# A change to a kernel

A Trainium2 kernel in raw Bass. Each change is traced through the code before it is run; then its result is given, and at the end why.

## The inputs

From the reference program:

~~~python
kernel_name = 'mk_xattn_ffn_d1_seqx_r4_6466b8'
~~~

The reference program's inputs, by name, type and shape:

~~~text
x: float32 [16, 128, 512]
ctx_2048: float32 [16, 128, 512]
L0_xattn_Wq: float32 [512, 512]
L0_xattn_Wk: float32 [128, 512]
L0_xattn_Wv: float32 [128, 512]
L0_xattn_Wfc: float32 [512, 512]
L0_xattn_bfc: float32 [512]
L0_ffn_w_gating: float32 [2, 512, 2048]
L0_ffn_w_linear: float32 [2048, 512]
~~~

## The kernel

This version passes the check below. Parts that the changes do not touch are left out, as marked.

~~~python
from contextlib import ExitStack
import concourse.bass as bass
from concourse import mybir
F32 = mybir.dt.float32
F32R = mybir.dt.float32r
F16 = mybir.dt.float16
BF16 = mybir.dt.bfloat16
FP8 = mybir.dt.float8e4
ALU = mybir.AluOpType
ACT = mybir.ActivationFunctionType
AX_X = mybir.AxisListType.X
AX_XY = mybir.AxisListType.XY
P = 128
D = 512
KT = D // P
BATCHES = 16
SEQ = 128
NB = 2
TOK = NB * SEQ
NP = BATCHES // NB
RING = 4 * NB
HEADS, GROUPS, HD = 32, 8, 16
HPG = HEADS // GROUPS
PAIRS = GROUPS // 2
HIDDEN = 2048
HT = HIDDEN // P
EPS = 1e-5
FP8_MAX = 240.0
QUARTER = HD ** -0.5
TILES = NB * GROUPS
LAG = 3
PBUF = LAG + 1
P32BUF = 3
VPARTS = 3
VW = VPARTS * HD + 1
UHEADS = 2 * HPG
USES = HEADS // UHEADS
SUMS = NB * USES
CHUNK = 1024
MAX_ROWS = 2
SROWS = 96
SGROUPS = HPG
NSG = NB * SGROUPS
UH = 4
UPB = HT // UH
W_KV, W_Q, W_FC, W_GATE, W_LIN = 0, 1, 3, 5, 5 + HT
CHUNKS = W_LIN + HT // 2
STAGES = 3
W_PLACE = ["q0", "q1", "q2", "st0", "st1", "p0", "p1", "st2", "x4", "x6", "g0", "g1"]
W_AHEAD, W_FREE = 2, len(W_PLACE)
W_PLACE += ["st0", "st1", "st2", "x4", "x6", "g0", "g1", "st0", "st1"]
W_PLACE += [("st2", "x6", "st0", "st1")[n % 4] for n in range(CHUNKS - W_LIN)]
W_DVE = [8, 10, 12, 14, 16, 18, 20] + list(range(W_LIN, CHUNKS, 2))
W_CLAMPED = [c for c in range(W_GATE, CHUNKS) if c not in W_DVE]
CLAMP_SLOTS = ((2, 5, 8, 10, 12, 14, 16), (3, 5, 8, 11))
DVE_SLOTS = ((3, 5, 7, 9, 11, 13, 15), (3, 5, 8, 11))
W_PARTS = (1, 1, 1, 1, 1)
WARM = 28
SLOTS = TILES + LAG + 1
# ... lines 60 to 70 stand in the diff
           False: dict(turn=0, project=(4, 5, 6, 7), residual=8, rstd=8, norm=9, turn2=13)}
def up_batches(p):
    if p < 0:
        return []
    got = [b for b in (NB * p - 1, NB * p) if b >= 0]
    return got + [NB * p + 1] if p == NP - 1 else got
def down_slots(p):
    got = up_batches(p - 1)
    return list(zip((0, GROUPS + 1) if len(got) > 1 else (GROUPS + 1,), got))
def units_through(p):
    return UPB * sum(len(up_batches(r)) for r in range(p + 1))
# ... lines 82 to 88 stand in the diff
    seq = [(("X", 0, 0), "G0"), (("X", 0, 1), "G1"), (("K", 0), "A0"), (("V", 0), "A1"),
           (("Q", 0, 0), "T0"), (("Q", 0, 1), "T1")]
    for g, name in enumerate("OAGO"):
        seq += pair(("S", 0, 0, g), name)
    seq += [(("M", 0, 0), "T0")]
    for g, name in enumerate("AGAG"):
        seq += pair(("S", 0, 1, g), name)
    for p in range(NP):
        q = p + 1
        if q < NP:
            seq += [(("K", q), "A0"), (("V", q), "A1")]
        seq += [(("M", p, 1), "A0")]
        if q < NP:
            seq += [(("X", q, 0), "A1"), (("X", q, 1), "A0"), (("Q", q, 0), "A1"), (("Q", q, 1), "A0")]
            for i in range(NB):
                for g in range(SGROUPS):
                    seq += pair(("S", q, i, g), "T" if early_group(q, i, g) else "A")
# ... lines 106 to 112 left out
def xattn_ffn_kernel(nc, x_d, ctx_d, w_d, bfc_d, out_d):
    ctx = ExitStack()
    with ctx:
        def sb(name, shape, dt):
            return ctx.enter_context(nc.sbuf_tensor(name, shape, dt))
        def sem(name):
            return ctx.enter_context(nc.semaphore(name))
        wk = sb("wk", [P, 2, KT, P], F32R)
        wv = sb("wv", [P, KT, 2, P], F32R)
        wq = sb("wq", [P, 2, KT, D], F32R)
        wfc = sb("wfc", [P, 2, KT, D], F32R)
        wgate8 = sb("wgate8", [P, HT, KT, 2, P], FP8)
        wlin8 = sb("wlin8", [P, HT, D], FP8)
        bias = sb("bias", [P, D], F32)
# ... lines 127 to 133 left out
        xr = sb("xr", [P, RING, D], F32)
# ... lines 135 to 137 left out
        xn = sb("xn", [P, NB, D], F32)
# ... lines 139 to 144 left out
        vt = sb("vt", [P, 2, NB, GROUPS, VW], BF16)
# ... lines 146 to 156 left out
        ao = sb("ao", [P, NB, D], F32)
        aoT = sb("aoT", [P, 2, KT, P], F32R)
        xn2 = sb("xn2", [P, NB, D], FP8)
# ... lines 160 to 162 left out
        gate = sb("gate", [P, 2, UH * SEQ], BF16)
        ff = sb("ff", [P, 2, UH * SEQ], BF16)
        prod = sb("prod", [P, 2, UH * SEQ], BF16)
        act8 = sb("act8", [P, NB, HT, SEQ], FP8)
        bn1 = sb("bn1", [P, NB, 6], F32)
        mv1 = sb("mv1", [P, NB, 2], F32)
        var1 = sb("var1", [P, NB], F32)
        rstd1 = sb("rstd1", [P, NB], F32)
        bn2 = sb("bn2", [P, NB, 6], F32)
        mv2 = sb("mv2", [P, NB, 2], F32)
        var2 = sb("var2", [P, NB], F32)
        rstd2 = sb("rstd2", [P, NB], F32)
        pairs = {name: ctx.enter_context(nc.psum_tensor(f"banks_{name}", [P, 2, D], F32)) for name in "ATOG"}
        A, T, O, G = ([pairs[name][:, n, :] for n in range(2)] for name in "ATOG")
        bank_named = {f"{name}{n}": pair[n] for name, pair in (("A", A), ("T", T), ("O", O), ("G", G)) for n in range(2)}
        up_bank = [(G[0], G[1]), (O[0], O[1])]
        x_in = [sem(f"x_in{r}") for r in range(RING)]
        c_in = sem("c_in")
        w_in = {name: sem(f"w_in_{name}") for name in dict.fromkeys(W_PLACE)}
        b_in = sem("b_in")
        k_masked, k_stacked, k_masked_first = sem("k_masked"), sem("k_stacked"), sem("k_masked_first")
        q_stacked = [sem(f"q_stacked{h}") for h in range(PAIRS)]
        m_stacked = [sem(f"m_stacked{i}") for i in range(NB)]
        stored = [sem(f"stored{r}") for r in range(RING)]
        parity_ok, filled, consts, sel_in, zeroed, ident8_ok = (
            sem("parity_ok"), sem("filled"), sem("consts"), sem("sel_in"), sem("zeroed"), sem("ident8_ok"))
        w_hi, w_clamp, w_cast, w_conv = sem("w_hi"), sem("w_clamp"), sem("w_cast"), sem("w_conv")
        w_lo = [sem(f"w_lo{c}") for c in range(W_GATE)]
        wk_lo = sem("wk_lo")
        c_hi, c_lo = sem("c_hi"), sem("c_lo")
        stat1, mv1_ok, var1_ok, rstd1_ok, xn_ok = (
            sem("stat1"), sem("mv1_ok"), sem("var1_ok"), sem("rstd1_ok"), sem("xn_ok"))
        xT_done, xT_hi, xT_lo = sem("xT_done"), sem("xT_hi"), sem("xT_lo")
        k_done, k_hi, k_lo = sem("k_done"), sem("k_hi"), sem("k_lo")
        v_done, v_half, v_sum, v_hi, v_rest, v_mid, v_ok = (
# ... lines 198 to 203 stand in the diff
        aoT_done, aoT_hi, aoT_lo, fc_done = sem("aoT_done"), sem("aoT_hi"), sem("aoT_lo"), sem("fc_done")
        x1_ok, stat2, mv2_ok, var2_ok, rstd2_ok, xn2_ok, x2T_done, x2T_ok = (
            sem("x1_ok"), sem("stat2"), sem("mv2_ok"), sem("var2_ok"), sem("rstd2_ok"), sem("xn2_ok"),
            sem("x2T_done"), sem("x2T_ok"))
        gate_done, ff_done, ff_ok, gelu_ok, prod_ok, act_ok = (
            sem("gate_done"), sem("ff_done"), sem("ff_ok"), sem("gelu_ok"), sem("prod_ok"), sem("act_ok"))
        lin_done, out_ok = sem("lin_done"), sem("out_ok")
        def tok(i):
            return slice(i * SEQ, (i + 1) * SEQ)
        def chunk_place(c):
            name = W_PLACE[c]
            if name[0] == "s":
# ... lines 216 to 219 left out
            return xr[:, r:r + 2, :].rearrange("p b n -> p (b n)")
# ... lines 221 to 233 left out
        def bank_free(key):
# ... lines 235 to 238 left out
                return v_sum, q + 1
            if kind == "X":
                return xT_lo, NB * q + key[2] + 1
            if kind == "Q":
                return q_lo, 2 * q + key[2] + 1
            if kind == "S":
                return max_ok, NSG * q + SGROUPS * key[2] + key[3] + 1
            return mrow_ok, NB * q + key[2] + 1
        def bank_of(*key):
            return bank_named[BANK_AT[key]]
        def group_banks(q, i, g):
            return pairs[BANK_AT["S", q, i, g, 0][0]]
# ... lines 251 to 263 stand in the diff
            return G[0]
        block = ctx.enter_context(nc.Block())
        @block.sync
        def _(sp):
            def load_chunk(c):
                before = [e for e in range(c) if W_PLACE[e] == W_PLACE[c]]
                if before:
                    sp.wait_ge(*chunk_free(before[-1]))
                sp.dma_start(chunk_place(c), w_d[c]).then_inc(chunk_in(c)[0], 16)
            def load_x(q):
                for b in (NB * q, NB * q + 1):
                    r = b % RING
                    if b >= RING:
                        sp.wait_ge(stored[r], 16 * (b // RING))
                    elif f"x{r - r % 2}" in W_PLACE:
                        sp.wait_ge(*chunk_free(last_of(f"x{r - r % 2}")))
                    sp.dma_start(xr[:, r, :], x_d[b]).then_inc(x_in[r], 16)
# ... lines 281 to 284 left out
            def mask_k(q):
                sp.wait_ge(k_hi, 2 * (q + 1))
                sp.wait_ge(s_done, NSG * q)
# ... lines 288 to 290 left out
            def stack_k(q, hp):
                if hp == 0:
                    sp.wait_ge(k_lo, 2 * (q + 1))
                    if q >= 2:
                        sp.wait_ge(st_done, TILES * (q - 1))
                for slot, part in enumerate((0, 0, 1)):
                    sp.dma_start(ks[32 * slot:32 * slot + 32, q % 2, hp, :, :].bitcast(F32),
                                 khl[32 * hp:32 * hp + 32, part, :, :].bitcast(F32)).then_inc(k_stacked, 16)
            def stack_q(q, hp):
                if hp == (0 if q else PAIRS // 2):
                    sp.wait_ge(q_lo, 2 * (q + 1))
                    if q:
                        sp.wait_ge(st_done, TILES * q)
# ... lines 304 to 308 left out
                for slot, part in enumerate((0, 1, 0)):
                    sp.dma_start(qs[32 * slot:32 * slot + 32, hp, :, :].bitcast(F32),
                                 cq[32 * hp:32 * hp + 32, part, :, :].bitcast(F32)).then_inc(q_stacked[hp], 16)
# ... lines 312 to 316 left out
            def store(b):
                sp.wait_ge(out_ok, b + 1)
                sp.dma_start(out_d[b], xr[:, b % RING, :]).then_inc(stored[b % RING], 16)
# ... lines 320 to 337 left out
            for p in range(NP):
                q = p + 1
                downs = up_batches(p - 1)
# ... lines 341 to 374 left out
            for b in up_batches(NP - 1):
                store(b)
            for r in range(RING):
                sp.wait_ge(stored[r], 16 * (BATCHES // RING))
        @block.tensor
        def _(pe):
# ... lines 381 to 387 left out
            def warm_up():
                pe.wait_ge(consts, 1)
                for _ in range(WARM):
                    pe.transpose(O[1][:, 0:P], ident[:, :], ident[:, :])
# ... lines 392 to 402 left out
            def project_v(q, b):
# ... lines 404 to 408 left out
                for k in range(KT):
                    for part in (1, 0):
                        mm = pe.matmul(out, cx[:, part, k, tok(b)], wv[:, k, :, :].rearrange("p a n -> p (a n)"),
                                       start=k == 0 and part == 1, stop=k == KT - 1 and part == 0)
                if b == NB - 1:
                    mm.then_inc(v_done, 1)
            def turn_x(q, i):
                if q == 0 and i == 0:
                    pe.wait_ge(consts, 1)
                pe.wait_ge(xn_ok, NB * q + i + 1)
                take_bank("X", q, i)
                for k in range(KT):
                    mm = pe.transpose(bank_of("X", q, i)[:, k * P:(k + 1) * P], xn[:, i, k * P:(k + 1) * P], ident[:, :])
                mm.then_inc(xT_done, 1)
# ... lines 423 to 436 left out
            def scores(q, i, j):
# ... lines 438 to 441 left out
                if early_group(q, i, j):
                    pe.wait_ge(phi_ok, TILES * q)
# ... lines 444 to 451 left out
            def turn_max(q, i):
                pe.wait_ge(max_ok, NSG * q + SGROUPS * (i + 1))
# ... lines 454 to 457 left out
                elif q:
                    pe.wait_ge(phi_ok, TILES * q)
                pe.transpose(m_bank(q, i)[:, 0:P], mneg[:, i, :].bitcast(F32), ident[:, :]).then_inc(mT_done, 1)
            def scores_t(p, n):
# ... lines 462 to 470 left out
                if n >= 2:
                    pe.wait_ge(phi_ok, TILES * p + n - 1)
                elif p >= 2:
                    if n == 0:
                        pe.wait_ge(x2T_ok, NB * (p - 1) + 1)
                    else:
                        pe.wait_ge(x1_ok, NB * (p - 1) + 1)
                elif p == 1:
                    pe.wait_ge(phi_ok, TILES * p - 1 + n)
                rows = slice(0, SROWS + MAX_ROWS)
                pe.matmul(T[n % 2][:, :], ks[rows, p % 2, g // 2, g % 2, tok(i)], qs[rows, g // 2, :, tok(i)],
                          start=True, stop=True).then_inc(st_done, 1)
            def weigh_values(p, n):
# ... lines 484 to 487 left out
                if n % 2 == 0:
                    if m >= 2:
                        pe.wait_ge(ao_ok, SUMS * p + m - 1)
                    elif p:
                        pe.wait_ge(gelu_ok, units_through(p - 1))
                        pe.wait_ge(ff_ok, units_through(p - 1))
                pe.wait_ge(plo_ok, TILES * p + n + 1)
                for j in range(HPG):
                    c = (HPG * (n % 2) + j) * VW
                    out = O[m % 2][:, c:c + VW]
                    pe.matmul(out, plo[:, (TILES * p + n) % PBUF, j * SEQ:(j + 1) * SEQ], vt[:, p % 2, i, g, :],
                              start=True, stop=False)
                    mm = pe.matmul(out, phi[:, (TILES * p + n) % PBUF, j * SEQ:(j + 1) * SEQ], vt[:, p % 2, i, g, :],
                                   start=False, stop=True)
                mm.then_inc(pv_done, 1)
            def turn_out(b):
                p = b // NB
# ... lines 505 to 513 stand in the diff
                for k in range(KT):
                    mm = pe.transpose(chain_banks(b)[0][:, k * P:(k + 1) * P], ao[:, b % NB, k * P:(k + 1) * P], ident[:, :])
                mm.then_inc(aoT_done, 1)
            def project_out(b, lo, hi):
                if lo == 0:
                    if b == 0:
                        pe.wait_ge(*chunk_free(W_FC))
                        pe.wait_ge(*chunk_free(W_FC + 1))
                    if b == BATCHES - 1:
                        pe.wait_ge(x1_ok, b)
                    elif not chain_in_e(b):
                        pe.wait_ge(phi_ok, TILES * (b // NB + 1))
# ... lines 526 to 531 stand in the diff
                if hi == KT:
                    mm.then_inc(fc_done, 1)
            def turn_x2(b):
                if b == 0:
# ... lines 536 to 541 stand in the diff
                                   start=True, stop=True)
                mm.then_inc(x2T_done, 1)
            def up(p, k, part):
                b, v = up_batches(p)[k // UPB], k % UPB
                u = UPB * b + v
                out = up_bank[u % 2][part]
                if part == 0:
                    if b == 0:
                        for c in range(W_GATE + UH * v, W_GATE + UH * (v + 1)):
                            pe.wait_ge(*chunk_free(c))
                    if v == 0:
                        pe.wait_ge(x2T_ok, b + 1)
                if k >= 2:
                    pe.wait_ge(ff_ok if part else gelu_ok, u - 1)
                elif k == 1:
# ... lines 557 to 562 stand in the diff
                                       start=kk == 0, stop=kk == KT - 1)
                mm.then_inc(ff_done if part else gate_done, 1)
            def down(b, lo, hi):
                if lo == 0:
                    pe.wait_ge(act_ok, UPB * (b + 1))
                    if b == BATCHES - 1:
                        pe.wait_ge(out_ok, b - 1)
                    elif b >= BATCHES - 3:
                        pe.wait_ge(mrow_ok, BATCHES)
                    else:
                        if b % NB or b == 0:
                            pe.wait_ge(gelu_ok, units_through((b + 1) // NB) - 1)
# ... lines 575 to 608 left out
            for g in range(2, SGROUPS):
                scores(0, 0, g)
            turn_max(0, 0)
            for g in range(SGROUPS):
                scores(0, 1, g)
            for p in range(NP):
                first, q = p == 0, p + 1
                downs = down_slots(p)
                chain, c_b = CHAIN_E[first], max(0, NB * p - 1)
                early = 0
                for n in range(SLOTS):
                    if n < TILES:
# ... lines 621 to 626 stand in the diff
                        if at <= n < at + GROUPS:
                            down(b, 2 * (n - at), 2 * (n - at) + 2)
                    if q < NP:
                        prepare(q, n)
                    if n == S_MAX:
                        turn_max(p, 1)
                    for k in range(KT):
                        if n == chain["project"][k]:
                            project_out(c_b, k, k + 1)
                    if n == (chain["turn2"] if q < NP else LAST_TURN2):
                        turn_x2(c_b)
                    if q < NP:
                        for g in range(early, early + S_EARLY.get(n, 0)):
                            scores(q, 0, g)
                        early += S_EARLY.get(n, 0)
# ... lines 642 to 649 stand in the diff
                        turn_max(q, 0)
                    up(p, k, 0)
                    if p and k == 1:
                        project_out(c_b, 0, KT)
                    if p and k == 3:
                        turn_x2(c_b)
                    for g in range(early, early + S_UNITS[ups][k]):
                        scores(q, *divmod(g, SGROUPS))
                    early += S_UNITS[ups][k]
                    up(p, k, 1)
                    if first and k == M_UNIT_0:
                        turn_max(q, 0)
                    if p == NP - 1:
                        if k == 4:
                            project_out(c_b + 1, 0, KT)
                        if k == 7:
                            turn_x2(c_b + 1)
                            down(c_b - 1, 0, HT)
            down(BATCHES - 2, 0, HT)
            down(BATCHES - 1, 0, HT)
        @block.scalar
        def _(act):
# ... lines 672 to 678 left out
            def chunk_cast(c):
                act.wait_ge(w_clamp, W_CLAMPED.index(c) + 1)
                act.activation(chunk_fp8(c), chunk_place(c), ACT.Copy, saturate=False).then_inc(w_cast, 1)
# ... lines 682 to 710 left out
            def xT_high(q, i):
                act.wait_ge(xT_done, NB * q + i + 1)
# ... lines 713 to 725 left out
            def weights(p, n):
                e = TILES * p + n
# ... lines 728 to 734 left out
                act.activation(p32[:, e % P32BUF, :], T[n % 2][:, :], ACT.Exp, scale=QUARTER).then_inc(p32_ok, 1)
                if e >= PBUF:
                    act.wait_ge(pv_done, e - PBUF + 1)
                act.activation(phi[:, e % PBUF, :], T[n % 2][:, :], ACT.Exp, scale=QUARTER).then_inc(phi_ok, 1)
            def out_hi(b):
                act.wait_ge(aoT_done, b + 1)
                if b:
                    act.wait_ge(fc_done, b)
                act.copy(aoT[:, 0, :, :], chain_banks(b)[0][:, :].rearrange("p (k n) -> p k n", k=KT)).then_inc(aoT_hi, 1)
            def x2_out(b):
                act.wait_ge(x2T_done, b + 1)
                if b >= NB:
                    act.wait_ge(ff_done, UPB * (b - 1))
                act.activation(x2T[:, b % NB, :, :], chain_banks(b)[2][:, :].rearrange("p (k n) -> p k n", k=KT), ACT.Copy,
                               saturate=False).then_inc(x2T_ok, 1)
            def gate_out(u):
                act.wait_ge(gate_done, u + 1)
                if u >= 2:
                    act.wait_ge(prod_ok, u - 1)
                act.activation(gate[:, u % 2, :], up_bank[u % 2][0][:, :], ACT.Gelu_apprx_tanh).then_inc(gelu_ok, 1)
            def ff_out(u):
                act.wait_ge(ff_done, u + 1)
                act.copy(ff[:, u % 2, :], up_bank[u % 2][1][:, :]).then_inc(ff_ok, 1)
# ... lines 758 to 761 left out
            def select_rows(b):
# ... lines 763 to 765 left out
                act.copy(ks[SROWS:P, b, :, :, :], sel.broadcast_to([P - SROWS, PAIRS, 2, TOK])).then_inc(sel_in, 1)
            def identity_fp8():
                act.activation(ident8[:, :], ident[:, :], ACT.Copy, saturate=False).then_inc(ident8_ok, 1)
# ... lines 769 to 780 left out
            def stack_first(hp):
# ... lines 782 to 786 left out
                for slot, part in enumerate((0, 1, 0)):
                    act.dma_start(qs[32 * slot:32 * slot + 32, hp, :, :].bitcast(F32),
                                  cq[32 * hp:32 * hp + 32, part, :, :].bitcast(F32)).then_inc(q_stacked[hp], 16)
# ... lines 790 to 819 left out
            clamped = list(W_CLAMPED[W_AHEAD:])
            for p in range(NP):
                first, q = p == 0, p + 1
                chain, c_b = CHAIN_E[first], max(0, NB * p - 1)
                for n in range(SLOTS):
                    if n < TILES:
                        weights(p, n)
                    if n == S_MAX:
                        max_rows(p, 1)
                    if first and n == SLOTS - 2:
                        select_rows(1)
                    if p < 2 and n - 2 in CLAMP_SLOTS[p]:
# ... lines 832 to 837 stand in the diff
                        if n == S_K[1]:
                            keys_hi(q)
                        if n == S_V[1]:
                            values_half(q)
                        if n == S_V[1] + 1:
                            values_hi(q)
                        for i in range(NB):
                            if n == S_X[i]:
                                xT_high(q, i)
                        if n == S_V[1] + 3:
                            values_mid(q)
                        for h in range(2):
                            if n == S_Q[first][4 * h + 3]:
                                queries_hi(q, h)
                    if n == TILES - 1:
                        gelu_table()
                ups = len(up_batches(p)) * UPB
# ... lines 855 to 862 stand in the diff
                        max_rows(q, 0)
                    gate_out(u)
                    if p and k == 3:
                        x2_out(c_b)
                    ff_out(u)
                    if first and k == M_UNIT_0:
                        max_rows(q, 0)
                    if p == NP - 1 and k == 7:
                        x2_out(c_b + 1)
                    if q + 1 < NP and k in (ups - 3, ups - 2):
                        context_hi(q + 1, k - ups + 3)
                if q < NP:
                    exp_table()
        @block.vector
        def _(dve):
            def low(dst, src, high):
                return dve.tensor_tensor(dst, src, high.bitcast(F32), ALU.subtract)
# ... lines 880 to 886 left out
                weight_lo(c, [(w[:, 1, rows, :], chunk_place(c).rearrange("p (k n) -> p k n", k=2), w[:, 0, rows, :])])
            def chunk(c):
                dve.wait_ge(*chunk_in(c))
                dve.tensor_scalar(chunk_fp8(c), chunk_place(c), FP8_MAX, -FP8_MAX, ALU.min, ALU.max,
                                  saturate=False).then_inc(w_conv, 1)
            def norm_stats(q):
                for i in range(NB):
                    b = NB * q + i
                    dve.wait_ge(x_in[b % RING], 16 * (b // RING + 1))
                    dve.bn_stats(bn1[:, i, :], xr[:, b % RING, :]).then_inc(stat1, 1)
                for i in range(NB):
                    dve.wait_ge(stat1, NB * q + i + 1)
# ... lines 899 to 908 stand in the diff
                rows = slice(2 * h, 2 * h + 2)
                dve.wait_ge(c_hi, 2 * q + h + 1)
                low(cx[:, 1, rows, :], cin[:, rows, :], cx[:, 0, rows, :]).then_inc(c_lo, 1)
            def keys_lo(q):
                dve.wait_ge(k_hi, 2 * (q + 1))
                for a in range(2):
                    dve.scalar_tensor_tensor(khl[:, 1, a, :], bank_of("K", q)[:, 0:TOK], parity[:, a:a + 1],
                                             khl[:, 0, a, :].bitcast(F32), ALU.mult, ALU.subtract).then_inc(k_lo, 1)
            def values_sum(q):
                dve.wait_ge(v_half, q + 1)
                dve.tensor_tensor(vsum[:, :, :], bank_of("V", q)[:, :].rearrange("p (b a n) -> p b a n", b=NB, a=2)[:, :, 0, :],
# ... lines 920 to 929 left out
            def maxima(q, i, j):
                dve.wait_ge(s_done, NSG * q + SGROUPS * i + j + 1)
# ... lines 932 to 934 left out
                dve.tensor_reduce(dst[:, :, :, j].rearrange("p a r -> p r a"),
                                  group_banks(q, i, j)[:, :, :].rearrange("p h (r a k) -> p (h r) a k", r=2, a=2),
                                  AX_X, ALU.max, negate=True).then_inc(max_ok, 1)
            def orec(b):
                return O[b][:, UHEADS * VW:UHEADS * VW + UHEADS].rearrange("p (h o) -> p h o", o=1)
            def sums(p, m):
                b = m % 2
                o = O[b][:, 0:UHEADS * VW].rearrange("p (h c) -> p h c", h=UHEADS)
                dve.wait_ge(pv_done, TILES * p + 2 * m + 2)
                dve.reciprocal(orec(b), o[:, :, VW - 1:VW]).then_inc(orec_ok, 1)
                dve.wait_ge(orec_ok, SUMS * p + m + 1)
                dve.tensor_reduce(osum[:, b, :].rearrange("p (h d) -> p h d", h=UHEADS),
                                  o[:, :, 0:VPARTS * HD].rearrange("p h (a d) -> p h d a", a=VPARTS),
                                  AX_X, ALU.add).then_inc(osum_ok, 1)
            def divide(p, m):
# ... lines 950 to 954 left out
                dve.tensor_tensor(ao[:, i, u * P:(u + 1) * P].rearrange("p (h d) -> p h d", h=UHEADS),
                                  osum[:, b, :].rearrange("p (h d) -> p h d", h=UHEADS),
                                  orec(b).broadcast_to([P, UHEADS, HD]),
                                  ALU.mult).then_inc(ao_ok, 1)
            def out_lo(b):
                dve.wait_ge(aoT_hi, b + 1)
                low(aoT[:, 1, :, :], chain_banks(b)[0][:, :].rearrange("p (k n) -> p k n", k=KT), aoT[:, 0, :, :]).then_inc(aoT_lo, 1)
            def residual(b):
                i = b % NB
                x1 = xr[:, b % RING, :]
                dve.wait_ge(xb_ok, b + 1)
                dve.wait_ge(fc_done, b + 1)
                dve.tensor_tensor(x1, x1, chain_banks(b)[1][:, :], ALU.add).then_inc(x1_ok, 1)
                dve.wait_ge(x1_ok, b + 1)
                dve.bn_stats(bn2[:, i, :], x1).then_inc(stat2, 1)
                dve.wait_ge(stat2, b + 1)
                dve.bn_aggr(mv2[:, i, :], bn2[:, i, :]).then_inc(mv2_ok, 1)
                dve.wait_ge(mv2_ok, b + 1)
                dve.tensor_scalar(var2[:, i:i + 1], mv2[:, i, 1:2], EPS, None, ALU.add).then_inc(var2_ok, 1)
            def norm2_apply(b):
                i = b % NB
                dve.wait_ge(rstd2_ok, b + 1)
                if b >= NB:
# ... lines 978 to 983 stand in the diff
                dve.tensor_tensor(prod[:, u % 2, :], gate[:, u % 2, :], ff[:, u % 2, :], ALU.mult).then_inc(prod_ok, 1)
            def act_fp8(u):
                b, v = divmod(u, UPB)
                if b >= NB and v == 0:
                    dve.wait_ge(lin_done, b - 1)
                dve.wait_ge(prod_ok, u + 1)
                dve.tensor_scalar(act8[:, b % NB, UH * v:UH * (v + 1), :].rearrange("p h n -> p (h n)"), prod[:, u % 2, :],
                                  FP8_MAX, -FP8_MAX, ALU.min, ALU.max, saturate=False).then_inc(act_ok, 1)
            def finish(b):
                x1 = xr[:, b % RING, :]
                dve.wait_ge(lin_done, b + 1)
# ... lines 995 to 1005 left out
            for i in range(NB):
                norm_apply(0, i)
# ... lines 1008 to 1022 left out
            for p in range(NP):
                first, q = p == 0, p + 1
                chain, c_b = CHAIN_E[first], max(0, NB * p - 1)
                downs = down_slots(p)
                early = 0
                for n in range(SLOTS + 1):
                    m, odd = divmod(n - LAG - 1, 2)
                    if q < NP and n < SLOTS:
                        for g in range(early, early + M_EARLY.get(n, 0)):
                            maxima(q, 0, g)
                        early += M_EARLY.get(n, 0)
                    for at, b in downs:
                        if n == at + GROUPS:
                            finish(b)
                    if odd and 0 <= m < SUMS:
# ... lines 1038 to 1047 stand in the diff
                        if n == S_K[1] + 1:
# ... lines 1049 to 1057 stand in the diff
                            if n == S_Q[first][4 * h + 3] + 1:
                                queries_lo(q, h)
                    if odd and 0 <= m < SUMS:
                        divide(p, m)
                    if p < 2 and n in DVE_SLOTS[p]:
# ... lines 1063 to 1072 stand in the diff
                        early = sum(S_EARLY.values())
                    if p and k == 2:
                        norm2_apply(c_b)
                    if p == NP - 1 and k == 5:
                        out_lo(c_b + 1)
                    for g in range(early, early + S_UNITS[ups][k]):
# ... lines 1079 to 1086 stand in the diff
                    if p == NP - 1 and k == 6:
                        residual(c_b + 1)
# ... lines 1089 to 1096 stand in the diff
        @block.gpsimd
        def _(pool):
            def norm_rstd(q):
                pool.wait_ge(var1_ok, q + 1)
                pool.tensor_tensor(rstd1[:, :], var1[:, :], half_neg[:, :], ALU.pow).then_inc(rstd1_ok, 1)
            def norm2_rstd(b):
                i = b % NB
                pool.wait_ge(var2_ok, b + 1)
                pool.tensor_tensor(rstd2[:, i:i + 1], var2[:, i:i + 1], half_neg[:, 0:1], ALU.pow).then_inc(rstd2_ok, 1)
            def context_lo(q, h):
                rows = slice(2 * h, 2 * h + 2)
                pool.wait_ge(c_hi, 2 * q + h + 1)
                pool.tensor_tensor(cx[:, 1, rows, :], cin[:, rows, :], cx[:, 0, rows, :].bitcast(F32), ALU.subtract).then_inc(c_lo, 1)
            def values_rest(q):
                pool.wait_ge(v_hi, q + 1)
                pool.tensor_tensor(vrest[:, :, :].rearrange("p b (g d) -> p b g d", g=GROUPS),
                                   vsum[:, :, :].rearrange("p b (g d) -> p b g d", g=GROUPS),
                                   vt[:, q % 2, :, :, 0:HD], ALU.subtract).then_inc(v_rest, 1)
            def values_low(q):
                pool.wait_ge(v_mid, q + 1)
                pool.tensor_tensor(vt[:, q % 2, :, :, 2 * HD:3 * HD], vrest[:, :, :].rearrange("p b (g d) -> p b g d", g=GROUPS),
                                   vt[:, q % 2, :, :, HD:2 * HD], ALU.subtract).then_inc(v_ok, 1)
            def weights_lo(p, n):
                e = TILES * p + n
                pool.wait_ge(phi_ok, e + 1)
                pool.tensor_tensor(plo[:, e % PBUF, :], p32[:, e % P32BUF, :], phi[:, e % PBUF, :],
                                   ALU.subtract).then_inc(plo_ok, 1)
            def add_bias(q, i):
                x1 = xr[:, (NB * q + i) % RING, :]
                if q == 0 and i == 0:
                    pool.wait_ge(b_in, 16)
                pool.wait_ge(xn_ok, NB * q + i + 1)
                pool.tensor_tensor(x1, x1, bias[:, :], ALU.add).then_inc(xb_ok, 1)
            def weight_low(c, dst, src, high):
                pool.wait_ge(w_hi, c + 1)
                pool.tensor_tensor(dst, src, high.bitcast(F32), ALU.subtract).then_inc(w_lo[c], 1)
# ... lines 1133 to 1144 stand in the diff
            pool.memset(ident[:, :], 0.0).then_inc(filled, 1)
            pool.memset(max_sel[:, :, :], 0.0).then_inc(filled, 1)
            pool.memset(half_neg[:, :], -0.5)
            pool.wait_ge(filled, 2)
            pool.affine_select(out=ident[:, :], in_=ident[:, :], compare_op=ALU.not_equal, fill=1.0, base=0,
                               pattern=[[-1, P]], channel_multiplier=1).then_inc(filled, 1)
            pool.wait_ge(filled, 3)
            rows = max_sel[SROWS:P, :, :]
            pool.affine_select(out=rows, in_=rows, compare_op=ALU.not_equal, fill=1.0, base=0,
                               pattern=[[-1, 2], [0, P]], channel_multiplier=1).then_inc(filled, 1)
            pool.wait_ge(filled, 4)
            pool.memset(mneg[:, :, :].bitcast(F32), 0.0).then_inc(consts, 1)
            pool.memset(vt[:, :, :, :, VW - 1:VW], 1.0)
# ... lines 1158 to 1162 left out
            for i in range(NB):
                add_bias(0, i)
# ... lines 1165 to 1170 left out
            for h in range(2):
                context_lo(1, h)
            clamped = list(W_CLAMPED[W_AHEAD:])
            for p in range(NP):
                first, q = p == 0, p + 1
                chain, c_b = CHAIN_E[first], max(0, NB * p - 1)
                for n in range(SLOTS):
                    if n < TILES:
                        weights_lo(p, n)
                    if q < NP:
                        if n == S_NORM:
                            norm_rstd(q)
                        if n == S_V[1] + 2:
                            values_rest(q)
                        if n == S_V[1] + 4:
# ... lines 1186 to 1209 stand in the diff
    import concourse.bacc as bacc
    from concourse.bass_utils import run_bass_kernel_spmd
    def host(name):
        return np.asarray(inputs[name])
    x = host("x")
    ctx = host("ctx_2048").reshape(NP, TOK, KT, P).transpose(0, 3, 2, 1)
    wk = host("L0_xattn_Wk").T.reshape(KT, P, P).transpose(1, 0, 2)
    wv = host("L0_xattn_Wv").T.reshape(KT, P, P).transpose(1, 0, 2)
    wq = host("L0_xattn_Wq").reshape(GROUPS, HPG, HD, KT, P).transpose(4, 3, 1, 0, 2)
    wfc = host("L0_xattn_Wfc").T.reshape(KT, P, D).transpose(1, 0, 2)
    gate = host("L0_ffn_w_gating").reshape(2, KT, P, HT, P).transpose(3, 2, 1, 0, 4)
    lin = host("L0_ffn_w_linear").reshape(HT // 2, 2, P, D).transpose(0, 2, 1, 3)
    w = np.concatenate([
# ... lines 1223 to 1225 left out
        gate.reshape(HT, P, CHUNK),
# ... lines 1227 to 1232 left out
    out = nc.dram_tensor("out", (BATCHES, SEQ, D), F32, kind="ExternalOutput").ap()
# ... lines 1234 to 1236 left out
~~~

## The check

Each version is built for the chip and then run in the instruction-level simulator with its race detector on. The run must end, and the outputs must be finite and agree with the reference within bounds. A version can fail by a data race, a semaphore race, a deadlock, NaN or inf, wrong values, a read of memory that it has not written, or a refusal by the build. The simulator fills memory that was never written with NaN and refuses most reads of bytes that still belong to an earlier tile. The race detector takes semaphore waits and drains, with what follows from them, as order. Queue order serves between TensorE's matmuls and transposes, except in the row-tile case below; on another engine it does not order a compute instruction's write after an earlier compute instruction's read, whatever the distance. It also counts as data races, when nothing orders them, two engines on one PSUM bank and 32-partition quadrant, reads included; two matmuls from different row tiles of one tiling mode into one bank and quadrant; and two Pool instructions in which different Q7 cores both read or both write the same 16 partitions, the cores being counted from each operand's start partition. A wait on an engine's compute instruction covers its earlier compute instructions. Most reads of SBUF or PSUM bytes last written under another tensor's name are refused, padding included.

## Change 1, to the kernel above

~~~diff
--- before.py
+++ after.py
@@ -60,11 +60,11 @@
 S_MAX = 3
 S_K, S_V, S_X = (0, 1), (2, 3), (5, 6)
 S_Q = {True: tuple(range(7, 15)), False: tuple(range(8, 16))}
-M_UNIT, M_UNIT_0 = 5 / 8, 2
+M_UNIT, M_UNIT_0 = 4 / 8, 2
 S_EARLY = {17: 1, 18: 1}
 M_EARLY = {18: 1}
 S_UNITS = {4: (2, 2, 1, 1), 8: (1, 1, 1, 1, 1, 1, 0, 0), 12: (0,) * 12}
-BIAS_SLOT = (5, 8)
+EVEN_TURN = 15
 S_NORM = 0
 LAST_TURN2 = 14
 CHAIN_E = {True: dict(turn=13, project=(14, 14, 15, 15), residual=16, rstd=16, norm=16, turn2=18),
@@ -82,7 +82,7 @@
 def chain_in_e(b):
     return b == 0 or (b % NB == 1 and b < BATCHES - 1)
 def early_group(q, i, g):
-    return q > 0 and i == 0 and g == 0
+    return q > 0 and i == 0 and g == 1
 def bank_sequence():
     def pair(key, name):
         return [(key + (side,), f"{name}{side}") for side in range(2)]
@@ -198,6 +198,7 @@
             sem("v_done"), sem("v_half"), sem("v_sum"), sem("v_hi"), sem("v_rest"), sem("v_mid"), sem("v_ok"))
         q_done, q_hi, q_lo = sem("q_done"), sem("q_hi"), sem("q_lo")
         xb_ok = sem("xb_ok")
+        root1_ok, root2_ok = sem("root1_ok"), sem("root2_ok")
         s_done, max_ok, mT_done, mrow_ok = sem("s_done"), sem("max_ok"), sem("mT_done"), sem("mrow_ok")
         st_done, p32_ok, phi_ok, plo_ok = sem("st_done"), sem("p32_ok"), sem("phi_ok"), sem("plo_ok")
         pv_done, orec_ok, osum_ok, ao_ok = sem("pv_done"), sem("orec_ok"), sem("osum_ok"), sem("ao_ok")
@@ -251,13 +252,15 @@
         def m_bank(q, i):
             return T[1] if q and i == 0 else bank_of("M", q, i)
         def early_done(q):
-            return NSG * q + 1
+            return NSG * q + 2
         def project_source(q, part):
             if q == 0:
                 return ks[:, 1, :, :, :].rearrange("p (u h) a n -> p u (h a) n", u=2)[:, part, :, :]
             return cx[:, part, :, :]
         def chain_banks(b):
-            return (G[1], G[1], G[1]) if chain_in_e(b) else (T[0], T[1], T[0])
+            if chain_in_e(b):
+                return G[1], G[1], G[1]
+            return (G[1] if b % NB == 0 else T[0]), T[1], T[0]
         def lin_bank(b):
             if b >= BATCHES - 3:
                 return A[b % 2]
@@ -505,9 +508,7 @@
                 if b == BATCHES - 1:
                     pe.wait_ge(x2T_ok, b)
                 elif not chain_in_e(b):
-                    pe.wait_ge(phi_ok, TILES * (p + 1) - 1)
-                    if p + 1 < NP:
-                        pe.wait_ge(max_ok, early_done(p + 1))
+                    pe.wait_ge(x2T_ok, b)
                 elif b:
                     pe.wait_ge(ff_ok, units_through(p) - 1)
                 pe.wait_ge(ao_ok, USES * (b + 1))
@@ -526,6 +527,8 @@
                         if b // NB + 1 < NP:
                             pe.wait_ge(max_ok, early_done(b // NB + 1))
                     pe.wait_ge(aoT_lo, b + 1)
+                    if chain_in_e(b) and b and b + 5 <= BATCHES:
+                        pe.wait_ge(xn_ok, b + 5)
                 for k in range(lo, hi):
                     mm = three(chain_banks(b)[1][:, :], [aoT[:, h, k, :] for h in range(2)],
                                [wfc[:, h, k, :] for h in range(2)], k == 0, k == KT - 1)
@@ -536,6 +539,10 @@
                     pe.wait_ge(ident8_ok, 1)
                 if chain_in_e(b):
                     pe.wait_ge(x1_ok, b + 1)
+                else:
+                    pe.wait_ge(phi_ok, TILES * (b // NB + 1) - 1)
+                    if b // NB + 1 < NP:
+                        pe.wait_ge(max_ok, early_done(b // NB + 1))
                 pe.wait_ge(xn2_ok, b + 1)
                 for k in range(KT):
                     mm = pe.matmul(chain_banks(b)[2][:, k * P:(k + 1) * P], xn2[:, b % NB, k * P:(k + 1) * P], ident8[:, :],
@@ -557,6 +564,8 @@
                     pe.wait_ge(ao_ok, SUMS * (p + 1) - 1 + part)
                 elif p:
                     pe.wait_ge(out_ok, up_batches(p - 1)[-1] + 1)
+                    if part:
+                        pe.wait_ge(aoT_lo, NB * p + 1)
                 for h in range(UH):
                     for kk in range(KT):
                         mm = pe.matmul(out[:, h * SEQ:(h + 1) * SEQ], wgate8[:, UH * v + h, kk, part, :], x2T[:, b % NB, kk, :],
@@ -621,6 +630,8 @@
                         scores_t(p, n)
                     if n == chain["turn"]:
                         turn_out(c_b)
+                    if p and n == EVEN_TURN:
+                        turn_out(NB * p)
                     if n >= LAG and n - LAG < TILES:
                         weigh_values(p, n - LAG)
                     for at, b in downs:
@@ -642,8 +653,6 @@
                 ups = len(up_batches(p)) * UPB
                 c_b = NB * p
                 for k in range(ups):
-                    if p and k == 0:
-                        turn_out(c_b)
                     if p == NP - 1 and k == 4:
                         turn_out(c_b + 1)
                     if p and q < NP and k == int(M_UNIT * ups):
@@ -832,6 +841,8 @@
                         chunk_cast(clamped.pop(0))
                     if n == chain["turn"]:
                         out_hi(c_b)
+                    if p and n == EVEN_TURN:
+                        out_hi(NB * p)
                     if n == (chain["turn2"] if q < NP else LAST_TURN2):
                         x2_out(c_b)
                     if q < NP:
@@ -855,8 +866,6 @@
                 c_b = NB * p
                 for k in range(ups):
                     u = UPB * up_batches(p)[0] + k
-                    if p and k == 0:
-                        out_hi(c_b)
                     if p == NP - 1 and k == 4:
                         out_hi(c_b + 1)
                     if p and q < NP and k == int(M_UNIT * ups):
@@ -899,10 +908,22 @@
                     dve.bn_aggr(mv1[:, i, :], bn1[:, i, :]).then_inc(mv1_ok, 1)
                 dve.wait_ge(mv1_ok, NB * (q + 1))
                 dve.tensor_scalar(var1[:, :], mv1[:, :, 1], EPS, None, ALU.add).then_inc(var1_ok, 1)
+            def root(column):
+                return G[1][:, column:column + 1]
+            def roots_1(q):
+                dve.wait_ge(rstd1_ok, q + 1)
+                dve.wait_ge(*((aoT_lo, NB * (q - 1)) if q >= 2 else (max_ok, NSG)))
+                dve.tensor_copy(G[1][:, 0:NB], rstd1[:, :]).then_inc(root1_ok, 1)
+            def roots_2(b):
+                dve.wait_ge(rstd2_ok, b + 1)
+                dve.tensor_copy(root(NB), rstd2[:, b % NB:b % NB + 1]).then_inc(root2_ok, 1)
+            def norm_apply_psum(q, i):
+                dve.wait_ge(root1_ok, q)
+                dve.wait_ge(xT_done, NB * (q - 1) + i + 1)
+                dve.scalar_tensor_tensor(xn[:, i, :], xr[:, (NB * q + i) % RING, :], mv1[:, i, 0:1],
+                                         root(i).broadcast_to([P, D]), ALU.subtract, ALU.mult).then_inc(xn_ok, 1)
             def norm_apply(q, i):
                 dve.wait_ge(rstd1_ok, q + 1)
-                if q:
-                    dve.wait_ge(xT_done, NB * (q - 1) + i + 1)
                 dve.tensor_scalar(xn[:, i, :], xr[:, (NB * q + i) % RING, :], mv1[:, i, 0:1], rstd1[:, i:i + 1],
                                   ALU.subtract, ALU.mult).then_inc(xn_ok, 1)
             def context_low(q, h):
@@ -978,6 +999,13 @@
                     dve.wait_ge(x2T_done, b - 1)
                 dve.tensor_scalar(xn2[:, i, :], xr[:, b % RING, :], mv2[:, i, 0:1], rstd2[:, i:i + 1],
                                   ALU.subtract, ALU.mult, saturate=False).then_inc(xn2_ok, 1)
+            def norm2_apply_psum(b):
+                i = b % NB
+                dve.wait_ge(root2_ok, (b + 1) // NB + 1)
+                if b >= NB:
+                    dve.wait_ge(x2T_done, b - 1)
+                dve.scalar_tensor_tensor(xn2[:, i, :], xr[:, b % RING, :], mv2[:, i, 0:1], root(NB).broadcast_to([P, D]),
+                                         ALU.subtract, ALU.mult, saturate=False).then_inc(xn2_ok, 1)
             def product(u):
                 dve.wait_ge(gelu_ok, u + 1)
                 dve.wait_ge(ff_ok, u + 1)
@@ -1038,10 +1066,13 @@
                         sums(p, m)
                     if n == chain["turn"] + 1:
                         out_lo(c_b)
+                    if p and n == EVEN_TURN + 1:
+                        out_lo(NB * p)
                     if n == chain["residual"]:
                         residual(c_b)
                     if n == chain["norm"] + 1:
-                        norm2_apply(c_b)
+                        roots_2(c_b)
+                        norm2_apply_psum(c_b)
                     if q < NP:
                         if n == S_NORM:
                             norm_stats(q)
@@ -1049,9 +1080,11 @@
                             keys_lo(q)
                         if n == S_V[1]:
                             values_sum(q)
+                        if n == S_NORM + 1:
+                            roots_1(q)
                         for i in range(NB):
                             if n == S_NORM + 2:
-                                norm_apply(q, i)
+                                norm_apply_psum(q, i)
                             if n == S_X[i] + 1:
                                 xT_low(q, i)
                         for h in range(2):
@@ -1063,10 +1096,7 @@
                         chunk(late.pop(0))
                 ups = len(up_batches(p)) * UPB
                 u0, c_b = UPB * up_batches(p)[0], NB * p
-                on_pool = q < NP
                 for k in range(ups):
-                    if p and k == 0:
-                        out_lo(c_b)
                     if q < NP and k == 0:
                         for g in range(early, sum(S_EARLY.values())):
                             maxima(q, 0, g)
@@ -1079,8 +1109,7 @@
                         maxima(q, *divmod(g, SGROUPS))
                     early += S_UNITS[ups][k]
                     if k:
-                        if not on_pool:
-                            product(u0 + k - 1)
+                        product(u0 + k - 1)
                         act_fp8(u0 + k - 1)
                     if p and k == 1:
                         residual(c_b)
@@ -1089,8 +1118,7 @@
                         norm2_apply(c_b + 1)
                     if p == NP - 1 and k == 8:
                         finish(BATCHES - 3)
-                if not on_pool:
-                    product(u0 + ups - 1)
+                product(u0 + ups - 1)
                 act_fp8(u0 + ups - 1)
             finish(BATCHES - 2)
             finish(BATCHES - 1)
@@ -1133,12 +1161,6 @@
             def square_low(c, w, h):
                 rows = slice(2 * h, 2 * h + 2)
                 weight_low(c, w[:, 1, rows, :], chunk_place(c).rearrange("p (k n) -> p k n", k=2), w[:, 0, rows, :])
-            def product(u):
-                pool.wait_ge(gelu_ok, u + 1)
-                pool.wait_ge(ff_ok, u + 1)
-                if u >= 2:
-                    pool.wait_ge(act_ok, u - 1)
-                pool.tensor_tensor(prod[:, u % 2, :], gate[:, u % 2, :], ff[:, u % 2, :], ALU.mult).then_inc(prod_ok, 1)
             def chunk_clamp(c):
                 pool.wait_ge(*chunk_in(c))
                 pool.tensor_scalar(chunk_place(c), chunk_place(c), FP8_MAX, -FP8_MAX, ALU.min, ALU.max).then_inc(w_clamp, 1)
@@ -1186,24 +1208,16 @@
                             values_low(q)
                     if p < 2 and n in CLAMP_SLOTS[p]:
                         chunk_clamp(clamped.pop(0))
-                    for i in range(NB):
-                        if p and n == BIAS_SLOT[i]:
-                            add_bias(p, i)
                     if n == chain["rstd"]:
                         norm2_rstd(c_b)
-                ups = len(up_batches(p)) * UPB
-                u0 = UPB * up_batches(p)[0]
-                for k in range(ups):
-                    if q < NP and k:
-                        product(u0 + k - 1)
-                    if p and k == 1:
-                        norm2_rstd(NB * p)
-                    if q + 1 < NP and k == ups - 1:
-                        context_lo(q + 1, 0)
+                if p:
+                    norm2_rstd(NB * p)
                 if q < NP:
-                    product(u0 + ups - 1)
+                    for i in range(NB):
+                        add_bias(q, i)
                 if q + 1 < NP:
-                    context_lo(q + 1, 1)
+                    for h in range(2):
+                        context_lo(q + 1, h)
             norm2_rstd(BATCHES - 1)
 def kernel(**inputs):
     import numpy as np
~~~

### Trace

1. The hunks in order.
- `M_UNIT` 5/8 to 4/8: `turn_max(q, 0)` and `max_rows(q, 0)` move from k=5 to k=4 when ups=8. `BIAS_SLOT` goes, `EVEN_TURN = 15` comes.
- `early_group`: the "T" pair now holds score group g=1, and g=0 goes to "A".
- New semaphores `root1_ok`, `root2_ok`.
- `early_done` becomes `NSG*q + 2`.
- `chain_banks`: even b>0 uses G[1] for the `ao` transpose, T[1] for the projection, T[0] for x2.
- `turn_out`: even b waits `x2T_ok >= b`.
- `project_out`: adds `xn_ok >= b+5` for chain batches.
- `turn_x2`: takes the `phi_ok` and `max_ok` waits.
- `up`: k=0, part 1 waits `aoT_lo >= NB*p+1`.
- PE, ACT, DVE: `turn_out`, `out_hi`, `out_lo` of `NB*p` move into slots 15, 15, 16.
- DVE: `roots_1`, `roots_2` write G[1] columns 0..2; `norm_apply_psum`, `norm2_apply_psum` read them.
- `product` runs on DVE only.
- Pool: `add_bias` moves after the slot loop; the unit loop goes, and `norm2_rstd(NB*p)` and `context_lo` now stand there without it.

2. Legality of the new operands. `dve.tensor_copy(G[1][:, 0:NB], rstd1)` writes fp32, a 4-byte dtype. `scalar_tensor_tensor` has one SBUF tensor, an SBUF pointer scalar and one PSUM tensor. The Trainium skill, PSUM — Partial Sum Buffer, allows VectorE one tensor input from PSUM and 4-byte writes. The same page says that two engines on one bank × quadrant collide even on disjoint columns, so each user of G[1] needs order by bank.

3. Slot constants. TILES=16, SLOTS=20, UPB=4, USES=4, SUMS=8, NSG=8. For p≥1 the chain has turn=0, project=4..7, residual=8, norm=9, turn2=13, with c_b=2p-1. For p=0 it has turn=13, project 14..15, residual 16, norm 16, turn2 18, with c_b=0.

4. G[1] in p=1 (q=2, c_b=1), in intended order. PE `turn_out(1)` at n=0, ACT `out_hi(1)`, DVE `out_lo(1)` at n=1 (`aoT_lo`=2). `roots_1(2)` waits `aoT_lo >= NB*(q-1)` = 2, which follows `aoT_hi` and `aoT_done`. `norm_apply_psum(2, i)` waits `root1_ok >= 2`: calls come for q=1, 2, so the count matches. Does the projection overwrite the roots early? `project_out(1, 0, 1)` waits `xn_ok >= 6`, and `xn_ok` after q=2 is 2·3 = 6. For b=11 it is 16 (q=7). For b=13, 18 > 16 skips the wait, and p=7 has no `roots_1`. Closed by the `xn_ok` line.

5. G[1] in p=0. `roots_1(1)` at n=1 waits `max_ok >= 8`. Prologue groups in G are (0,0,2) and (0,1,1), (0,1,3); the last `maxima` gives 8, after `s_done`. PE then writes G[1] in `turn_out(0)` at n=13. Is it behind `norm_apply_psum(1, i)`? It waits `ao_ok >= 4`, raised by DVE `divide` after n=2, and a wait on an engine's compute instruction covers its earlier compute instructions. Ordered.

6. `roots_2(c_b)` at n = norm+1. It writes G[1] column 2 after waiting `rstd2_ok >= b+1`. That follows Pool on `var2_ok`, then `mv2_ok`, `stat2`, `x1_ok`, so `residual(b)`, the read of G[1], has finished, and `fc_done` before it. The count `(b+1)//NB + 1` gives 1 for b=0, 2 for b=1, 3 for b=3, 8 for b=13: one call per p. PE `turn_x2(b)` waits `xn2_ok >= b+1`, raised by the reader of `root(NB)`. No overlap.

7. Even turn, p=1: `turn_out(2)` at n=15 waits `x2T_ok >= 2`, raised by `x2_out(1)` at n=13, the last reader of G[1]. It also waits `ao_ok >= 12` = SUMS·1 + 4. `divide(1, 3)` runs at n−4 = 7, n=11, and needs `pv_done` from `weigh_values(1, 7)` at PE slot 10. It arrives before slot 15. For p=7, `LAST_TURN2`=14 < 15. `out_hi(2)` waits `fc_done >= 2` (slot 7). `up(1, 0, 1)` writes G[1] after `aoT_lo >= 3`, from `out_lo(2)` at DVE n=16. No cycle.

8. Does `down` share G[1]? The printed `lin_bank` ends in `return G[0]`, or A for the last three. The lines between are left out. `roots_1(2)` also follows ACT's `ff_out` read of G[1] through `turn_out(1)`'s `ff_ok` wait.

9. T banks after the swap of `early_group`. PE slot 17 issues `scores(q,0,0)` into A, slot 18 `scores(q,0,1)` into T, after `phi_ok >= TILES*q`, the last exp read of T. In the passing version T[0] was held by `turn_out` after `max_ok`; that use is gone. `project_out(2p)` at k=1 writes T[1] after `max_ok >= NSG*q+2`, the increment of `maxima(q,0,1)`, which DVE issues at k=0. `turn_x2(2p)` at k=3 writes T[0] after the same wait. For p=0, `turn_max(1,0)` into T[1] waits `max_ok >= 12`. The `take_bank` body for A is left out; `bank_free` derives from the sequence, where g=0 now follows `("Q", q, 1)`.

10. `turn_max(q,0)` at k=4 needs `max_ok >= 8q+4`. Groups 2 and 3 are scored at k=0, 1 and reduced at DVE k=0, 1. It writes T[1], last read by `residual(2p)`. `turn_x2(2p)` at k=3 has already waited `xn2_ok >= 2p+1`, raised after that residual on DVE. ACT `max_rows` at k=4 follows `x2_out` at k=3 on another bank. `mneg` handling is in left-out lines.

11. `product` on DVE. Printed waits are `gelu_ok`, `ff_ok >= u+1`; the line between them and the multiply is not printed. Its write to `prod[u%2]` follows `act_fp8(u-2)`'s read on the same engine. The passing DVE version ran 12 units at p=7 with the same function, so the hazard has the same shape for every u≥2; the deciding wait is left out. `gate_out(u)` waits `prod_ok >= u-1`, produced at DVE k−1. `ff_out(u)` is ordered after that wait on ACT's queue.

12. Pool order. After the slots of p: `norm2_rstd(2p)` waits `var2_ok >= 2p+1` from DVE k=1 `residual(2p)`, which waits `xb_ok >= 2p+1`. `add_bias(p, ·)` was issued at the end of p−1, giving `xb_ok` = 2p+2. It waits `xn_ok`, raised after `norm_apply_psum` read `xr`. `norm_stats` reads come earlier on DVE and are covered. `context_lo(q+1, h)` waits on `c_hi` from ACT at k = ups−3, ups−2, which need no later Pool work. Its write to `cx[:, 1]` follows from `context_hi`, whose waits are left out.

13. `rstd1`, `mv1`, `rstd2` reuse. Pool rewrites `rstd1` after `var1_ok >= q+1`, a later DVE instruction than `roots_1(q-1)`. `rstd2[i]` is rewritten after `var2_ok` likewise. `mv1` is rewritten after `stat1` waits, which cover the previous norm. The removed `xT_done` wait of `norm_apply` only mattered for q>0 and reappears in the PSUM form.

14. Weighing. Every printed user of G[1], T[0] and T[1] is chained by a wait whose count matches, and no wait cycle appears. Remaining risk lies in left-out lines and in how the simulator treats the PSUM broadcast operand. The riskiest new access is the roots in G[1] beside the projection matmul, closed by `pe.wait_ge(xn_ok, b + 5)`. The forecast is a pass.

Verdict before the run: it passes the check (chance of passing: 66 in 100).

### Result

The version passed the check. It also gave the right result on a Trainium2 chip.

## Why change 1 passed

A near version failed with a data race:

~~~text
PsumBankConflict: PSUM bank conflict (core 0): PE WRITE(banks_O) and the earlier DVE WRITE(banks_O) both use PSUM bank 4, partitions 0-31, and nothing orders them: the earlier instruction is DVE instruction #34 and engine PE is only synchronized with DVE instructions through #27.
Prior Instruction I-7502 : DVE TensorCopy wait:S[rstd1_ok]>=2 out=[dt.float32@banks_O_set+400:[[1024, 128], [1, 2]]] in=[dt.float32@rstd1_set:[[2, 128], [1, 2]]]  update:S[root1_ok]++1
[cut]
~~~

From that version to this one:

~~~diff
--- before.py
+++ after.py
@@ -35,5 +35,4 @@
 VW = VPARTS * HD + 1
 UHEADS = 2 * HPG
-ROOTS = UHEADS * VW + UHEADS
 USES = HEADS // UHEADS
 SUMS = NB * USES
@@ -529,4 +528,6 @@
                             pe.wait_ge(max_ok, early_done(b // NB + 1))
                     pe.wait_ge(aoT_lo, b + 1)
+                    if chain_in_e(b) and b and b + 5 <= BATCHES:
+                        pe.wait_ge(xn_ok, b + 5)
                 for k in range(lo, hi):
                     mm = three(chain_banks(b)[1][:, :], [aoT[:, h, k, :] for h in range(2)],
@@ -909,8 +910,9 @@
                 dve.tensor_scalar(var1[:, :], mv1[:, :, 1], EPS, None, ALU.add).then_inc(var1_ok, 1)
             def root(column):
-                return O[0][:, ROOTS + column:ROOTS + column + 1]
+                return G[1][:, column:column + 1]
             def roots_1(q):
                 dve.wait_ge(rstd1_ok, q + 1)
-                dve.tensor_copy(O[0][:, ROOTS:ROOTS + NB], rstd1[:, :]).then_inc(root1_ok, 1)
+                dve.wait_ge(*((aoT_lo, NB * (q - 1)) if q >= 2 else (max_ok, NSG)))
+                dve.tensor_copy(G[1][:, 0:NB], rstd1[:, :]).then_inc(root1_ok, 1)
             def roots_2(b):
                 dve.wait_ge(rstd2_ok, b + 1)
~~~

The change parks the layer-norm roots in a PSUM bank, so each new VectorE access needs order against the bank's other engines. The deciding rule comes from the Trainium skill, PSUM — Partial Sum Buffer: two engines on one bank and quadrant collide even on disjoint columns.

The near version put the roots in `O[0]` at `ROOTS` = 8·49 + 8 = 400, the `+400` of the message. Its `roots_1` waited only on `rstd1_ok`; `rstd1_ok>=2` is q=1. The reported PE write to `banks_O` was not ordered after that copy: PE was synchronized with DVE through #27 and the copy is #34. The write is likely `weigh_values(0, 0)`, whose printed lines wait, for p=0, only on `plo_ok`. Unused columns gave no protection.

This version uses `G[1]` and fences both sides. Before the copy, `roots_1` waits `max_ok >= NSG` for q=1, covering the score matmuls in G, and `aoT_lo >= NB * (q - 1)` for q≥2, covering the transpose and ACT's `out_hi`. After it, `project_out` waits `xn_ok >= b + 5` (6 for b=1, 16 for b=11), raised by `norm_apply_psum`, the last reader of the roots. For b=0, `turn_out` waits `ao_ok >= 4`, raised by a later DVE instruction. Removing either wait singly: not run.

The trace in hindsight. Step 4 decided it, with step 5 for p=0: the waits `aoT_lo >= 2`, `xn_ok >= 6` and `max_ok >= 8` are the lines the near version lacked, and the counts hold. A slip in step 9: "In the passing version T[0] was held by `turn_out` ... that use is gone"; b=15 still gets `T[0]` from `chain_banks`, after `x2T_ok >= 15`. Step 8 is wrong that lines of `lin_bank` are left out: the function is printed whole and returns `A[b % 2]` or `G[0]`, never `G[1]`. Step 11 is wrong that a wait inside `product` is left out: the multiply follows the `ff_ok` wait directly. Its write to `prod` is ordered by `dve.wait_ge(prod_ok, u + 1)` in `act_fp8` of unit u-1, which waits on `product(u-1)` and so covers the earlier read by `act_fp8(u-2)`. Steps 9, 10 and 12 rested on left-out lines: `take_bank`, `mneg`, `context_hi`. The pass settles these and the PSUM broadcast operand for the check; the chip run gave right values.

To carry over. When a change places a small VectorE operand in a PSUM bank that matmuls also use, find one wait that puts the copy after the bank's previous user and one that puts the next matmul after the operand's last reader, first trip included. Free columns in the bank do not replace either wait.
